# A change to a kernel

A Trainium2 kernel in raw Bass. Each change is traced through the code before it is run; then its result is given, and at the end why.

## The inputs

From the reference program:

~~~python
kernel_name = 'mk_xattn_ffn_d4_seqx_r4_f731e7'
~~~

The reference program's inputs, by name, type and shape:

~~~text
x: float32 [2, 1024, 256]
ctx_1024: float32 [2, 64, 256]
itok_BxS_8_8191: int32 [2, 1024]
itok_BxS2_1_8191: int32 [2, 64]
mask_BxSxS2_if1: int32 [2, 1024, 64]
L0_xattn_w_cq: float32 [256]
L0_xattn_b_cq: float32 []
L0_xattn_w_c: float32 [256]
L0_xattn_b_c: float32 []
L0_xattn_w_q: float32 [256]
L0_xattn_b_q: float32 []
L0_xattn_W_l: float32 [256, 1024]
L0_xattn_b_l: float32 [256]
L0_ffn_wqkv: float32 [2, 256, 1536]
L0_ffn_q_scale: float32 [2, 64]
L0_ffn_k_scale: float32 [2, 64]
L0_ffn_wo: float32 [2, 512, 256]
L0_ffn_ln_g: float32 [2, 256]
L0_ffn_ln_b: float32 [2, 256]
L0_ffn_w1: float32 [2, 256, 1364]
L0_ffn_b1: float32 [2, 1364]
L0_ffn_w2: float32 [2, 682, 256]
L0_ffn_b2: float32 [2, 256]
L1_ffn_w_router: float32 [8, 256]
L1_ffn_w_gate: float32 [512, 256]
L1_ffn_w_down: float32 [8, 256, 512]
L2_xattn_w_q: float32 [256, 256]
L2_xattn_b_q: float32 [256]
L2_xattn_w_k: float32 [256, 256]
L2_xattn_b_k: float32 [256]
L2_xattn_w_v: float32 [256, 256]
L2_xattn_b_v: float32 [256]
L2_xattn_w_o: float32 [256, 256]
L2_xattn_b_o: float32 [256]
L2_ffn_clip_x: float32 [1]
L2_ffn_clip_down: float32 [1]
L2_ffn_w_gate: float32 [704, 256]
L2_ffn_w_up: float32 [704, 256]
L2_ffn_w_down: float32 [256, 704]
L3_xattn_W_q: float32 [256, 256]
L3_xattn_W_k: float32 [256, 256]
L3_xattn_W_v: float32 [256, 256]
L3_xattn_W_o: float32 [256, 256]
L3_ffn_gate_w: float32 [256, 8]
L3_ffn_w1: float32 [8, 256, 512]
L3_ffn_w2: float32 [8, 512, 256]
~~~

## The kernel

This version passes the check below. Parts that the changes do not touch are left out, as marked.

~~~python
from contextlib import ExitStack
import numpy as np
import concourse.bass as bass
from concourse import mybir
ALU = mybir.AluOpType
ACT = mybir.ActivationFunctionType
AX = mybir.AxisListType
F32 = mybir.dt.float32
BF16 = mybir.dt.bfloat16
I32 = mybir.dt.int32
U32 = mybir.dt.uint32
P = 128
BATCH, SEQ, D = 2, 1024, 256
CTX = 64
DCH = D // P
TILES = SEQ // P
ALL_TILES = BATCH * TILES
EPS = 1e-5
MASKED = -1e30
LIFT = 16
class Signal:
    def __init__(self, sem):
        self.sem, self.base, self.per = sem, LIFT, 0
    def each(self, per):
        assert per <= LIFT
        self.per = per
    def at(self, turn, k=1):
        return turn * self.per + (self.base + k)
    def before(self, turn, k=1):
        return turn * self.per + (self.base + k - self.per)
    def close(self, turns=1):
        self.base += self.per * turns
class Chain:
    def __init__(self, sem):
        self.sem = sem
    def begin(self, engine):
        self.engine, self.n = engine, 0
        engine.sem_clear(self.sem)
    def link(self, instruction):
        self.n += 1
        instruction.then_inc(self.sem, 1)
        self.engine.wait_ge(self.sem, self.n)
# ... lines 43 to 48 left out
def flat(ap):
    return ap.rearrange("p a b -> p (a b)")
# ... lines 51 to 63 left out
        self.probs_ready = new("probs_ready")
        self.probsT_psum = new("probsT_psum")
        self.probsT_ready = new("probsT_ready")
        self.mix_psum = new("mix_psum")
        self.mix_ready = new("mix_ready")
        self.mixT_psum = new("mixT_psum")
        self.mixT_ready = new("mixT_ready")
        self.out_psum = new("out_psum")
        self.x_done = new("x_done")
# ... lines 73 to 87 left out
        self.kT_ready = new("kT_ready")
# ... lines 89 to 125 left out
        self.bias_added = new("bias_added")
# ... lines 127 to 135 left out
        self.scaled = new("scaled")
# ... lines 137 to 140 left out
def build(nc, dram, out):
    with ExitStack() as ctx:
        def sem(name):
            return ctx.enter_context(nc.semaphore(name))
        e = Env(nc, dram, out)
        sb = lambda name, shape, dt=F32: ctx.enter_context(nc.sbuf_tensor(name, shape, dt))
        e.psum = ctx.enter_context(nc.psum_tensor("banks", [P, 8, 512], F32))
        e.ps = [e.psum[:, i, :] for i in range(8)]
# ... lines 149 to 151 left out
        e.ident = sb("ident", [P, P])
# ... lines 153 to 155 left out
        e.ctxT = sb("ctxT", [P, DCH, BATCH, CTX])
        e.ctxT2 = sb("ctxT2", [P, DCH, BATCH, 2, CTX])
        e.ctx_tok = sb("ctx_tok", [P, BATCH, D])
# ... lines 159 to 168 left out
        e.chain = {n: Chain(sem(f"{n}_order")) for n in ("dve", "act", "pool", "pe")}
# ... lines 170 to 193 left out
def begin(per, *signals):
    for n in signals:
        n.each(per)
def end(turns, *signals):
    for n in signals:
        n.close(turns)
def stats_dve(e, v, it, b):
    s, dve, row = e.s, e.chain["dve"], tile_of(e.x, it, b)
# ... lines 202 to 224 left out
    both = in_group(e.mean_var, g)
# ... lines 226 to 241 left out
    for ch in range(DCH):
        mm = pe.transpose(e.ps[bank][:, ch * P:(ch + 1) * P], e.cs[:, b, ch * P:(ch + 1) * P], e.ident[:])
    mm.then_inc(s.cT_psum.sem, 1)
def copy_cT(e, act, it, b, bank, used):
# ... lines 246 to 248 left out
    e.nc.scalar.copy(flat(e.cT[:, b, :, :]), e.ps[bank][:, 0:D]).then_inc(s.cT_ready.sem, 1)
def turned_maximum_pe(e, pe, per_partition, one_row, n, bank):
    s = e.s
    pe.wait_ge(s.max_ready.sem, s.max_ready.at(0, 1))
    pe.transpose(e.ps[bank][0:n, 0:P], per_partition, e.ident[:]).then_inc(s.maxima_turned.sem, 1)
    pe.wait_ge(s.maximum_spread.sem, s.maximum_spread.at(0))
    pe.transpose(e.ps[bank][:, P:P + n], one_row, e.ident[0:n, 0:n]).then_inc(s.allreduce.sem, 1)
# ... lines 256 to 263 left out
        self.it, self.b, self.k = it, b, b + 1
        self.n = it * BATCH + b if isinstance(it, int) else None
def pipeline(engine, order, turns, width, item, first, step, cuts=None, wait=None, depth=3):
# ... lines 267 to 285 left out
def turns_of_tiles(engine, order, first, step, depth=3):
    pipeline(engine, order, TILES, 1, lambda it, n: it, first, step, depth=depth)
def tiles(engine, order, first, step, depth=3):
    pipeline(engine, order, TILES, BATCH, Tile, first, step, depth=depth)
# ... lines 290 to 294 left out
        for to, of in ahead.given:
# ... lines 296 to 298 left out
        sb = memory(e, ctx, "l0_ffn_in")
# ... lines 300 to 318 left out
class L0Xattn(Ahead):
    def __init__(self, e, ctx):
        sb = memory(e, ctx, "l0_xattn_in")
        self.w_l = sb("w_l", [P, 8, D])
# ... lines 323 to 325 left out
        super().__init__(e, "l0_xattn", ((e.ident, "ident"), (e.ctxT, "ctxT"), (self.wcol, "L0_w3"), (self.b3, "L0_b3")))
# ... lines 327 to 350 left out
def l0_xattn(e, given, x_loaded, ffn):
    nc, s, d, ps = e.nc, e.s, e.dram, e.ps
    with ExitStack() as ctx:
        sb = memory(e, ctx, "l0_xattn")
        w_l, wcol, b3, b_l = given.w_l, given.wcol, given.b3, given.b_l
# ... lines 356 to 358 left out
        c_all = sb("c_all", [P, ALL_TILES, D])
        cT_all, w_c = ffn.y, ffn.w_c
        nmax = sb("nmax", [P, ALL_TILES])
# ... lines 362 to 370 stand in the diff
        ngtop = sb("ngtop", [P, BATCH])
        b_att = sb("b_att", [P, ALL_TILES])
        b_att_sum = sb("b_att_sum", [P, BATCH])
        rden = sb("rden", [P, BATCH])
        q2c = sb("q2c", [P, BATCH, DCH])
        weighted = sb("weighted", [P, D])
        dve, act, pool = (e.chain[n] for n in ("dve", "act", "pool"))
# ... lines 378 to 388 stand in the diff
            @block.sync
            def _(sp):
                sp.dma_start(b_l[:], d["L0_b_l"].broadcast_to((P, D))).then_inc(e.loaded, 16)
                load(e, sp, (e.ctx_tok, "ctx_tok"), (w_l, "L0_W_l"), (e.ctxT2, "ctxT2"))
# ... lines 393 to 397 left out
            def _(pe):
                def queries():
                    pe.wait_ge(given.loaded, given.all)
                    for ch in range(DCH):
                        mm = pe.matmul(ps[OUT][0:1, 0:BATCH * CTX], wcol[:, ch, 2:3], e.ctxT[:, ch, :, :],
                                       start=ch == 0, stop=ch == DCH - 1)
                    mm.then_inc(s.prep_psum.sem, 1)
                def transposes(it):
                    pe.wait_ge(s.c_ready.sem, s.c_ready.at(it))
                    pe.wait_ge(s.cT_ready.sem, s.cT_ready.before(it))
                    for b in range(BATCH):
                        for ch in range(DCH):
                            mm = pe.transpose(ps[C_BANK][:, (b * DCH + ch) * P:(b * DCH + ch + 1) * P], e.cs[:, b, ch * P:(ch + 1) * P], e.ident[:])
                    mm.then_inc(s.cT_psum.sem, 1)
                def scores(it):
                    pe.wait_ge(s.cT_ready.sem, s.cT_ready.at(it))
                    pe.wait_ge(s.probs_ready.sem, s.probs_ready.before(it, 2))
                    pe.matmul(ps[SCORES][:, 0:BATCH * CTX], e.ones[:], q_bias[:], start=True, stop=False, skip_group_check=True)
                    for b in range(BATCH):
                        own = slice(b * CTX, (b + 1) * CTX)
                        for ch in range(DCH):
                            mm = pe.matmul(ps[SCORES][:, own], e.cT[:, b, ch, :], qcat[:, ch, b, :], start=False, stop=ch == DCH - 1,
# ... lines 420 to 451 stand in the diff
                    transposes(one)
                    pe.wait_ge(s.prep_ready.sem, s.prep_ready.at(0))
                    pe.wait_ge(s.ones_set.sem, s.ones_set.at(0))
                    scores(one)
                    transposes(two)
                    probs_transposed(one)
                    scores(two)
# ... lines 459 to 476 stand in the diff
                    act_.wait_ge(s.cT_psum.sem, s.cT_psum.at(it))
                    act_.wait_ge(s.scores_psum.sem, s.scores_psum.before(it))
                    act_.wait_ge(s.cT_kept.sem, s.cT_kept.before(it))
                    nc.scalar.copy(e.cT[:].rearrange("p b c n -> p (b c n)"), ps[C_BANK]).then_inc(s.cT_ready.sem, 1)
                def exp(it):
                    act_.wait_ge(s.max_ready.sem, s.max_ready.at(it))
                    act_.wait_ge(s.probsT_psum.sem, s.probsT_psum.before(it))
                    for b in range(BATCH):
                        nc.scalar.activation(a[:, b, :], ps[SCORES][:, b * CTX:(b + 1) * CTX], ACT.Exp,
                                             bias=nmax[:, bass.ds(it + b * TILES, 1)],
# ... lines 487 to 499 stand in the diff
                    exp(one)
# ... lines 501 to 515 stand in the diff
                    v.wait_ge(s.cT_psum.sem, s.cT_psum.before(it))
                    v.wait_ge(s.c_kept.sem, s.c_kept.before(it))
                    for b in range(BATCH):
                        k = it + b * TILES
                        c = v.tensor_scalar(e.cs[:, b, :], tile_of(e.x, it, b), flat(e.mean_var[:, bass.ds(k, 1), 0:1]),
                                            e.rstd[:, bass.ds(k, 1)], ALU.subtract, ALU.mult)
                    c.then_inc(s.c_ready.sem, 1)
                def maxima(it):
                    v.wait_ge(s.scores_psum.sem, s.scores_psum.at(it))
# ... lines 525 to 547 stand in the diff
                def queries():
                    v.wait_ge(given.loaded, given.all)
                    for ch in range(DCH):
                        v.tensor_scalar(qcat[:, ch, :, :], e.ctxT[:, ch, :, :], wcol[:, ch, 0:1],
# ... lines 552 to 555 left out
                    v.tensor_scalar(q_bias[0:1, :], ps[OUT][0:1, 0:BATCH * CTX], b_sum[0:1, 0:1], None, ALU.add)\
                     .then_inc(s.prep_ready.sem, 1)
                    v.tensor_copy(e.ident_bf[:], e.ident[:])
                def first(one, two, three):
                    v.memset(e.zero_eps[:, 0:1], 0.0)
                    dve.link(v.memset(e.zero_eps[:, 1:2], EPS))
                    stats(0)
                    queries()
                    v.wait_ge(s.ln_rstd.sem, s.ln_rstd.at(0, 1))
                    normal(one)
                    stats(1)
# ... lines 567 to 572 stand in the diff
                    maxima(two)
# ... lines 574 to 579 stand in the diff
                        normal(four)
# ... lines 581 to 587 stand in the diff
                p.memset(e.ones[:], 1.0).then_inc(s.ones_set.sem, 1)
                pool.link(p.memset(e.neg_half[:], -0.5))
                group_stats_pool(e, p, 0)
                for it in range(TILES):
                    p.wait_ge(s.c_ready.sem, s.c_ready.at(it))
                    p.tensor_copy(pair_of(c_all[:], it), e.cs[:]).then_inc(s.c_kept.sem, 1)
# ... lines 594 to 596 left out
                        p.wait_ge(e.loaded, e.loads)
                    p.wait_ge(s.cT_ready.sem, s.cT_ready.at(it))
                    p.tensor_copy(pair_of(cT_all[:], it), e.cT[:].rearrange("p b c n -> p b (c n)")).then_inc(s.cT_kept.sem, 1)
# ... lines 600 to 605 stand in the diff
            n.each(1)
        s.sums_psum.each(2)
        SPREAD = 32
        PARTS_OF_SUM = P // SPREAD
        with nc.Block(no_gpsimd_drain=True) as block:
            @block.vector
            def _(v):
# ... lines 613 to 618 left out
                v.tensor_copy(weighted[:], ps[1][:, 0:D]).then_inc(s.mix_ready.sem, 1)
                dve.link(v.reciprocal(rden[:], ps[0][:, 0:BATCH]))
# ... lines 621 to 623 left out
                for b in range(BATCH):
                    for ch in range(DCH):
                        v.scalar_tensor_tensor(w_c[:, b, ch, :], w_l[:, 6 + ch, :], q2c[:, b, ch:ch + 1],
                                               w_l[:, ch, :], ALU.mult, ALU.add)
            @block.scalar
            def _(act_):
# ... lines 630 to 633 left out
                ex.then_inc(s.probs_ready.sem, 1)
# ... lines 635 to 644 left out
            def _(pe):
                pe.wait_ge(s.cT_kept.sem, s.cT_kept.base)
                turned_maximum_pe(e, pe, top[:], gtop_row[:], BATCH, 2)
                pe.wait_ge(s.probs_ready.sem, s.probs_ready.at(0))
                pe.matmul(ps[0][:, 0:BATCH], e.ones[:], b_att_sum[:], start=True, stop=True)
                each = ALL_TILES // PARTS_OF_SUM
# ... lines 651 to 656 left out
                pe.wait_ge(s.mix_ready.sem, s.mix_ready.at(0))
                for ch in range(DCH):
                    for b in range(BATCH):
                        own = slice(b * P // BATCH, (b + 1) * P // BATCH)
# ... lines 661 to 665 left out
HEADS, DH = 8, 64
# ... lines 667 to 678 left out
    for at, first, n in ((0, 0, FULL), (FULL, HID, FULL), (2 * FULL, FULL, LAST), (2 * FULL + GATES_AT, HID + FULL, LAST)):
# ... lines 680 to 689 left out
class AttentionEnd:
# ... lines 691 to 705 left out
    def add(self, v, t):
        e, dve, own = self.e, self.e.chain["dve"], self.e.x[:, t::TILES, :]
# ... lines 708 to 715 left out
        v.tensor_tensor(e.mean_var[:, t::TILES, :], e.mean_var[:, t::TILES, :],
                        e.zero_eps[:].unsqueeze(1).broadcast_to((P, BATCH, 2)), ALU.add).then_inc(self.added.sem, 1)
# ... lines 718 to 721 left out
    def end(self):
        end(TILES, self.in_psum, self.added, self.rstd_ready)
def l0_ffn(e, ffn):
    nc, s, d, ps = e.nc, e.s, e.dram, e.psum
    dve, act, pool = (e.chain[n] for n in ("dve", "act", "pool"))
    with ExitStack() as ctx:
        sb = memory(e, ctx, "l0_ffn")
# ... lines 729 to 772 left out
        scaled = s.ln_rstd.base
        begin(4, s.ln_var, s.ln_rstd)
        begin(4 * FPAIRS, s.hid_psum, s.gate_ready, s.ff_ready)
        before = AttentionEnd(e, ffn)
# ... lines 777 to 784 left out
        SCORES, RDEN_T, MIXED, OUT, SHIFTED, H2_T = 2, 2, 3, 4, 4, 5
# ... lines 786 to 813 left out
        with nc.Block(no_gpsimd_drain=True) as block:
# ... lines 815 to 823 left out
            def _(p):
# ... lines 825 to 838 left out
                def widened(m):
                    p.wait_ge(s.rden_ready.sem, s.rden_ready.at(m.turn, m.k))
                    p.wait_ge(s.mixT_psum.sem, s.mixT_psum.at(m.turn, m.k - 1))
                    p.tensor_tensor(rden_wide[:].rearrange("p (h x) -> p h x", x=DH), rden[:, m.b, :].unsqueeze(2).broadcast_to((P, HEADS, DH)),
                                    e.ones[:, 0:1].unsqueeze(2).broadcast_to((P, HEADS, DH)), ALU.mult).then_inc(s.rden_wide.sem, 1)
# ... lines 844 to 870 left out
                def step(old, now, new, after):
                    if now:
                        widened(now)
                    if new:
                        norms(new)
                    if now:
                        shift_rstd(now)
                    if new:
                        q_norms(new)
                    if now:
                        bias_y1(now)
                    if old and old.closes and old.q > 0:
                        rstd_of(old.i, old.q - 1)
                    if old and old.closes and old.q == 3:
                        rstd_of(old.i, 3)
                layers(p, pool, lambda layer: None, opening, step)
            @block.tensor
            def _(pe):
# ... lines 889 to 911 left out
                def scores(m):
                    pe.wait_ge(s.qT_ready.sem, s.qT_ready.at(m.turn, m.k))
                    pe.wait_ge(s.kT_ready.sem, s.kT_ready.at(m.turn, m.k))
                    for g in range(2):
                        if g == 1:
                            pe.wait_ge(s.h2T_ready.sem, s.h2T_ready.at(m.turn, m.k - 1))
                        for half in range(2):
                            for n in range(2):
                                own, j = slice(n * DH, (n + 1) * DH), 2 * g + half
                                mm = pe.matmul(ps[:, SCORES + 2 * g + n, half * 2 * P:(half + 1) * 2 * P], qT[own, m.b, j, :],
                                               flat(kT[own, m.b, j, :, :]), start=True, stop=True, skip_group_check=True)
                                if half == 1:
                                    mm.then_inc(s.scores_psum.sem, 1)
                def probs_transposed(m):
                    for j in range(4):
                        pe.wait_ge(s.probs_ready.sem, s.probs_ready.at(m.turn, 4 * (m.k - 1) + j + 1))
# ... lines 928 to 931 left out
                def mixed(m):
# ... lines 933 to 936 left out
                    mm.then_inc(s.mixT_psum.sem, 1)
# ... lines 938 to 946 left out
                def attention_out(m):
                    pe.wait_ge(s.mix_ready.sem, s.mix_ready.at(m.turn, m.k))
# ... lines 949 to 951 left out
                    mm.then_inc(s.out_psum.sem, 1)
# ... lines 953 to 962 left out
                def ffn_up(m, pair):
# ... lines 964 to 970 left out
                    for j in (2 * pair, 2 * pair + 1):
                        for n in range(1 if j == FCH - 1 else 2):
                            at, to = n * FULL + j * P if j < FCH - 1 else 2 * FULL, (2 * (j % 2) + n) * P
                            for ch in range(DCH):
                                mm = pe.matmul(ps[:, HIDDEN[pair], to:to + P], w1[:, ch, at:at + P],
                                               h2T[:, ch, m.b, :], start=(j % 2, n, ch) == (0, 0, 0), stop=ch == DCH - 1,
                                               skip_group_check=True)
# ... lines 978 to 1054 left out
            def _(a):
# ... lines 1056 to 1066 left out
                def copy_hT(m):
# ... lines 1068 to 1073 left out
                    nc.scalar.copy(hT[:, m.b, 1 - m.odd, 1, 0:1], ps[:, Y_T, D - 1:D]).then_inc(s.hT_ready.sem, 1)
# ... lines 1075 to 1079 left out
                def copy_v(m):
                    a.wait_ge(s.v_psum.sem, s.v_psum.at(m.turn, m.k))
                    a.wait_ge(s.mixed_psum.sem, s.mixed_psum.at(m.turn, m.k - 2))
                    nc.scalar.copy(vv[:, m.b, m.odd, :], ps[:, V, :]).then_inc(s.v_ready.sem, 1)
                def copy_qT(m):
                    a.wait_ge(s.qkT_psum.sem, s.qkT_psum.at(m.turn, m.k))
                    a.wait_ge(s.scores_psum.sem, s.scores_psum.at(m.turn, 4 * (m.k - 2)))
                    nc.scalar.copy(flat(qT[:, m.b, :, :]), ps[:, Q_T, :]).then_inc(s.qT_ready.sem, 1)
                def probs(m):
                    for slot in range(HEADS):
# ... lines 1090 to 1093 left out
                        if slot % 2:
                            ex.then_inc(s.probs_ready.sem, 1)
                def copy_pT(m):
                    for j in range(2, 4):
                        a.wait_ge(s.probsT_psum.sem, s.probsT_psum.at(m.turn, 4 * (m.k - 1) + j + 1))
                        nc.scalar.copy(flat(pT[:, m.b, 4 * j:4 * j + 4, :]), ps[:, SCORES + j, :]).then_inc(s.pT_act.sem, 1)
                def copy_rdenT(m):
                    a.wait_ge(s.mixT_psum.sem, s.mixT_psum.at(m.turn, m.k))
                    a.wait_ge(s.mix_ready.sem, s.mix_ready.at(m.turn, m.k - 1))
                    nc.scalar.copy(flat(rdenT[:]), ps[:, RDEN_T, :]).then_inc(s.mixT_ready.sem, 1)
# ... lines 1104 to 1157 left out
            def _(v):
# ... lines 1159 to 1205 left out
                def copy_kT(m):
                    v.wait_ge(s.qkT_psum.sem, s.qkT_psum.at(m.turn, m.k))
                    v.wait_ge(s.scores_psum.sem, s.scores_psum.at(m.turn, 4 * (m.k - 2)))
                    v.tensor_copy(kT[:, m.b, :, m.odd, :], ps[:, K_T, :].rearrange("p (j n) -> p j n", j=4))\
                     .then_inc(s.kT_ready.sem, 1)
                def maxima(m):
# ... lines 1212 to 1216 left out
                    scaled = dve.mark(score_scale(0))
                    if m.q == 0:
                        scaled = dve.mark(v.tensor_copy(mask_now[:], flat(mask_even[:, bass.ds(m.i, 1), :])))
                    mask = mask32[:, 2, :] if m.odd else mask_now[:]
                    for j in range(4):
# ... lines 1222 to 1224 left out
                        scaled = after
# ... lines 1226 to 1266 left out
                def gated(m, pair):
# ... lines 1268 to 1270 left out
                    for j in (2 * pair, 2 * pair + 1):
                        col, of = 2 * DCH + j, 2 * (j % 2) * P
                        own = units(j)
# ... lines 1274 to 1369 left out
    for to, of in pairs:
# ... lines 1371 to 1375 left out
def l1_xattn(e, *following):
    nc, s, ps = e.nc, e.s, e.ps
    dve = e.chain["dve"]
    with ExitStack() as ctx:
        sb = memory(e, ctx, "l1_xattn")
# ... lines 1381 to 1384 left out
        rec = sb("a_rec", [P, BATCH])
        nmax = sb("nmax", [P, BATCH])
        aT = sb("aT", [P, P])
        two = (s.c_ready, s.cT_psum, s.cT_ready, s.scores_psum, s.max_ready, s.probs_ready, s.mix_psum, s.mix_ready, s.ln_var, s.ln_rstd)
        begin(2, *two)
        begin(1, s.probsT_psum, s.probsT_ready, s.mask_ready)
        with nc.Block(no_gpsimd_drain=True) as block:
# ... lines 1392 to 1396 left out
            def _(pe):
# ... lines 1398 to 1401 left out
                def scores(it):
                    for b in range(BATCH):
                        pe.wait_ge(s.cT_ready.sem, s.cT_ready.at(it, b + 1))
                        pe.wait_ge(s.probs_ready.sem, s.probs_ready.before(it, b + 1))
                        pe.matmul(ps[2 + b][:, 0:BATCH * CTX], e.ident_bf[:], mask[:, bass.ds(it, 1), :].broadcast_to((P, BATCH, CTX)),
                                  start=True, stop=False)
                        for ch in range(DCH):
                            mm = pe.matmul(ps[2 + b][:, 0:BATCH * CTX], e.cT[:, b, ch, :], flat(e.ctxT[:, ch, :, :]), start=False, stop=ch == DCH - 1)
                        mm.then_inc(s.scores_psum.sem, 1)
# ... lines 1411 to 1414 left out
                def mix(it):
                    pe.wait_ge(s.probsT_ready.sem, s.probsT_ready.at(it))
                    for b in range(BATCH):
                        own = slice(b * CTX, (b + 1) * CTX)
# ... lines 1419 to 1421 left out
                def first(new, after):
                    transposes(new)
                    scores(new)
                    transposes(after)
                def step(now, new, after):
                    probs_transposed(now)
                    if new is not None:
                        scores(new)
                    mix(now)
                    if after is not None:
                        transposes(after)
                turns_of_tiles(pe, e.chain["pe"], first, step)
            @block.scalar
            def _(act_):
                def copy(it):
                    for b in range(BATCH):
                        copy_cT(e, act_, it, b, b, s.scores_psum)
# ... lines 1439 to 1449 left out
                def first(new, after):
                    copy(new)
                    exp(new)
                    copy(after)
                def step(now, new, after):
                    copy_aT(now)
                    if new is not None:
                        exp(new)
                    if after is not None:
                        copy(after)
# ... lines 1460 to 1486 left out
                def first(new, after):
                    v.wait_ge(s.ln_rstd.sem, s.ln_rstd.base)
                    normal(new)
                    normal(after)
                    maxima(new)
                def step(now, new, after):
                    reciprocals(now)
                    if new is not None:
                        maxima(new)
                    if after is not None:
                        normal(after)
                    add(now)
# ... lines 1499 to 1511 left out
ITEMS = ALL_TILES * CHOICES
# ... lines 1513 to 1520 left out
    at = np.cumsum([0] + [len(r) for r in rows])
# ... lines 1522 to 1524 left out
        sb = memory(e, ctx, stage + "_in")
# ... lines 1526 to 1534 left out
class Plan:
    def __init__(self, e, ctx, stage, n_tiles, row_width):
        sb = memory(e, ctx, stage)
        self.c_all = sb("c_all", [P, ALL_TILES, D])
# ... lines 1539 to 1544 left out
        self.pairs = e.nc.dram_tensor(f"{stage}_pairs", (P * ITEMS, D), F32).ap()
# ... lines 1546 to 1548 left out
def route(e, ctx, stage, given, plan, n_tiles, w_gate=None, spare=None):
    nc, s, ps = e.nc, e.s, e.ps
    dve = e.chain["dve"]
    sb = memory(e, ctx, stage)
# ... lines 1553 to 1557 left out
    c_all, weights, rows = plan.c_all, plan.weights, plan.rows
# ... lines 1559 to 1604 left out
    with nc.Block(no_gpsimd_drain=True) as block:
# ... lines 1606 to 1627 left out
        def _(pe):
# ... lines 1629 to 1638 left out
            def logits(g):
                pe.wait_ge(s.cT_ready.sem, s.cT_ready.at(0, g + 1))
                for t in (2 * g, 2 * g + 1):
                    for ch in range(DCH):
                        mm = pe.matmul(ps[LOGITS][:, t * E8:t * E8 + P], cT[:, t, ch, :], given.router[:, ch, :], start=ch == 0, stop=ch == DCH - 1,
                                       skip_group_check=True)
# ... lines 1645 to 1683 left out
        def _(v):
# ... lines 1685 to 1772 left out
            for half in range(2):
                own = slice(half * ITEMS // 2, (half + 1) * ITEMS // 2)
# ... lines 1775 to 1792 left out
QCH = -(-QI // P)
# ... lines 1794 to 1798 left out
GU_PIECES = 4
class L2Ffn:
    def __init__(self, e, ctx):
        sb = memory(e, ctx, "l2_ffn_kept")
# ... lines 1803 to 1812 left out
        sb = memory(e, ctx, "l2_ffn_raw")
# ... lines 1814 to 1817 left out
class Quantiser:
    BANK = 6
    def __init__(self, e, ctx, ffn, raw):
        sb = memory(e, ctx, "l2_ffn_weights")
# ... lines 1822 to 1827 left out
    def begin(self):
        s = self.e.s
        begin(1, s.probs_ready, s.ones_set, s.inv_ready, s.scaled, s.clipped, s.prep_ready, s.prep_psum, s.up_w_ready)
    def end(self):
        s = self.e.s
        end(1, s.probs_ready, s.ones_set, s.inv_ready)
        end(PIECES, s.scaled, s.clipped, s.prep_ready, s.prep_psum, s.up_w_ready)
    def of_piece(self, k, gu, d):
        if k < GU_PIECES:
            own = slice(k * 2 * QCH // GU_PIECES, (k + 1) * 2 * QCH // GU_PIECES)
# ... lines 1838 to 1855 left out
        for ch in range(DCH):
# ... lines 1857 to 1870 left out
        of = self.of_piece(k, raw.w_gu, raw.w_d)
        first = k * 2 * QCH // GU_PIECES if k < GU_PIECES else 2 * QCH + k - GU_PIECES
# ... lines 1873 to 1877 left out
        of = self.of_piece(k, self.raw.w_gu, self.raw.w_d)
# ... lines 1879 to 1886 left out
        e, s, ps = self.e, self.e.s, self.e.ps
# ... lines 1888 to 1904 left out
        e, s, ps, ffn = self.e, self.e.s, self.e.ps, self.ffn
        v.wait_ge(s.prep_psum.sem, s.prep_psum.at(k))
        banks = e.psum[:, self.BANK:self.BANK + 2, :].rearrange("p a n -> p (a n)")
# ... lines 1908 to 1916 left out
def shared_hidden_experts(e, ctx, stage, plan, w_down, quantiser, diag):
    nc, s, ps = e.nc, e.s, e.ps
# ... lines 1919 to 1922 left out
    OUT = 3
    SCALED_FROM, CLIPPED_FROM, TURNED_FROM = 1, 4, 11
    DIAGONAL_AT, OF_ONE = (0, 1, 2, 3, 18, 19, 20, 21), ITEMS // 8
# ... lines 1926 to 1928 left out
    with nc.Block(no_gpsimd_drain=True) as block:
# ... lines 1930 to 1968 left out
        def _(v):
            dve.begin(v)
            quantiser.scales(v, dve)
            for t in range(n_tiles):
# ... lines 1973 to 1979 left out
                if t in DIAGONAL_AT:
                    at = DIAGONAL_AT.index(t) * OF_ONE
                    own = slice(at, at + OF_ONE)
# ... lines 1983 to 1999 left out
def own_experts(e, ctx, stage, plan, n_tiles, up_weight, down_weight):
    nc, s, ps = e.nc, e.s, e.ps
    dve = e.chain["dve"]
    sb = memory(e, ctx, stage)
    turns = n_tiles // WIDTH
    c_all, rows, pairs, expert_of, token, to_pair = plan.c_all, plan.rows, plan.pairs, plan.expert_of, plan.token, plan.to_pair
    row = sb("row", [P, WIDTH, D])
# ... lines 2007 to 2009 left out
    per = DCH * MOE_HID // D
# ... lines 2011 to 2013 left out
    three = (s.row_copied, s.rowT_psum, s.rowT_ready, s.up_psum, s.upT_ready, s.down_psum, s.y_copied, s.up_w_ready, s.y_free)
# ... lines 2015 to 2070 left out
            def first(new, after):
                row_transposed(new)
                row_transposed(after)
                up_product(new)
            def step(now, new, after):
                if new:
                    up_product(new)
                if after:
                    row_transposed(after)
                down_product(now)
# ... lines 2081 to 2095 left out
            def first(new, after):
                copy_rowT(new)
                copy_rowT(after)
                silu(new)
            def step(now, new, after):
                if new:
                    silu(new)
                if after:
                    copy_rowT(after)
                copy_y(now)
# ... lines 2106 to 2116 left out
            def first(new, after):
                copy_weights(new)
                copy_weights(after)
                copy_row(new)
                copy_row(after)
            def step(now, new, after):
                if after:
                    copy_row(after)
                    copy_weights(after)
# ... lines 2126 to 2129 left out
    nc, s, ps = e.nc, e.s, e.ps
# ... lines 2131 to 2234 left out
PARTS = 3
XH, XD = 16, 16
class Xattn(Ahead):
    def __init__(self, e, ctx, name, biased, before=None):
        sb = memory(e, ctx, name + "in")
# ... lines 2240 to 2258 left out
def cross_attention(e, name, biased, sink, given, *following):
    nc, s, ps = e.nc, e.s, e.ps
    dve, pool = e.chain["dve"], e.chain["pool"]
    with ExitStack() as ctx:
        sb = memory(e, ctx, name)
# ... lines 2264 to 2276 left out
        rec = sb("rec", [P, BATCH, XH])
# ... lines 2278 to 2297 left out
        two = (s.c_ready, s.cT_psum, s.cT_ready, s.scores_psum, s.max_ready, s.probs_ready, s.rden_ready, s.scaled, s.probsT_psum, s.probsT_ready,
               s.mixT_psum, s.mixT_ready, s.out_psum, s.x_done, s.ln_var, s.ln_rstd,
               s.q_psum, s.q_ready) + ((s.bias_added,) if biased else ())
        begin(1, *once)
        begin(2, s.prep_psum, *two)
        CQ, MO, SCORES, PROBS_T, KEYS, VALUES = 0, 1, 2, 6, 6, 7
# ... lines 2304 to 2397 left out
                def step(behind):
                    behind(queries, 2)
                    behind(projected, 5)
                    behind(probs_transposed, 4)
                    behind(scores, 2)
                    behind(transposed, 1)
                    behind(mix_transposed, 4)
# ... lines 2405 to 2438 left out
                def step(behind):
                    behind(exp, 3)
                    behind(copy_probsT, 4)
                    behind(copy_c, 1)
                    behind(copy_oT, 4)
                    behind(normal, 0)
                    behind(copy_qT, 1)
# ... lines 2446 to 2526 left out
                def step(behind):
                    behind(subtract, 3)
                    behind(stats, 6)
                    behind(add, 5)
                    behind(denominators, 3)
                    behind(maxima, 2)
# ... lines 2533 to 2552 left out
                def step(behind):
                    behind(scale, 3)
                    behind(rstd, 7)
                    if biased:
                        behind(add_bias, 0)
# ... lines 2558 to 2565 left out
    nc, s, ps = e.nc, e.s, e.ps
# ... lines 2567 to 2569 left out
        sb = memory(e, ctx, "l2_ffn")
        w_gu = sb("scratch", [P, 2 * QCH, D])
        amax = sb("amax", [P, ALL_TILES])
        one = sb("one_max", [P, 1])
# ... lines 2574 to 2577 left out
        c_all = sb("c_all", [P, ALL_TILES, D])
# ... lines 2579 to 2626 left out
        def unrolled(engine, order, turns, width, item, first, step, depth):
            order.begin(engine)
            items = [item(n // width, n % width) for n in range(turns * width)] + [None] * depth
            first(*items[0:depth - 1])
            for n in range(turns * width):
                step(*items[n:n + depth])
        def pairs(engine, order, first, step):
            unrolled(engine, order, TILES // 2, 2, Pair, first, step, 3)
        two = (s.scaled, s.clipped, s.c_ready, s.cT_psum, s.cT_ready, s.h_max)
# ... lines 2636 to 2657 left out
                def first(new, after):
                    transposes(new)
                def step(now, new, after):
                    if new:
                        transposes(new)
                    hidden(now)
# ... lines 2664 to 2666 left out
                def copy(m):
                    act_.wait_ge(s.cT_psum.sem, s.cT_psum.at(m.turn, m.k))
                    act_.wait_ge(s.hidden_psum.sem, s.hidden_psum.before(m.turn, QCH * m.k))
                    nc.scalar.copy(xqT[:, m.slot, :, :, :].rearrange("p b c n -> p (b c n)"), ps[m.slot]).then_inc(s.cT_ready.sem, 1)
# ... lines 2671 to 2676 left out
                def first(new, after):
                    copy(new)
                def step(now, new, after):
                    if new:
                        copy(new)
                    gates(now)
# ... lines 2683 to 2699 left out
                def first(new, after):
                    clip(new)
                    clip(after)
                def step(now, new, after):
                    if after:
                        clip(after)
                    product(now)
                    largest(now)
# ... lines 2708 to 2717 left out
                def first(new, after):
                    scale(new)
                    scale(after)
                    rounded(new)
                    rounded(after)
                def step(now, new, after):
                    if after:
                        scale(after)
                        rounded(after)
# ... lines 2727 to 2766 left out
                def first(zero, one, two, three):
                    scale(zero)
                    scale(one)
                    rounded(zero)
                    scale(two)
                    rounded(one)
                    scale(three)
                def step(zero, one, two, three, four):
                    if two:
                        rounded(two)
                    if four:
                        scale(four)
# ... lines 2779 to 2787 left out
                def first(zero, one, two, three):
                    down(zero)
                    down(one)
                def step(zero, one, two, three, four):
                    if two:
                        down(two)
# ... lines 2794 to 2808 left out
                def first(zero, one, two, three):
                    clip(zero)
                    clip(one)
                    scaled_out(zero)
                    clip(two)
                def step(zero, one, two, three, four):
                    if one:
                        scaled_out(one)
                    stats(zero)
                    if three:
                        clip(three)
# ... lines 2820 to 2832 left out
                def first(zero, one, two, three):
                    add(zero)
                def step(zero, one, two, three, four):
                    if one:
                        add(one)
                    rstd(zero)
# ... lines 2839 to 2853 left out
    one = np.float32
# ... lines 2855 to 2860 left out
    both = lambda w: np.stack([w * scale, w / scale], 1)
# ... lines 2862 to 2885 left out
    columns = lambda l: np.concatenate([f["L0_ffn_ln_g"][l], f["L0_ffn_ln_b"][l], padded(f["L0_ffn_b1"][l, :HID]),
                                        padded(f["L0_ffn_b1"][l, HID:])]).reshape(-1, P).T
# ... lines 2888 to 2894 left out
    own, before, none = np.where(k <= q, 0, MASKED), np.where(k >= q, 0, MASKED), np.full((P, P), MASKED)
# ... lines 2896 to 2938 left out
~~~

## The check

Each version is built for the chip and then run in the instruction-level simulator with its race detector on. The run must end, and the outputs must be finite and agree with the reference within bounds. A version can fail by a data race, a semaphore race, a deadlock, NaN or inf, wrong values, a read of memory that it has not written, or a refusal by the build. The simulator fills memory that was never written with NaN and refuses most reads of bytes that still belong to an earlier tile.

## Change 1, to the kernel above

~~~diff
--- before.py
+++ after.py
@@ -362,9 +362,10 @@
         a = sb("a", [P, 2, CTX])
         a_sum = sb("a_sum", [P, ALL_TILES])
         a_rec = sb("a_rec", [P, 2])
-        aT = sb("aT", [P, P])
-        uv = sb("uv", [P, 2, 2, D])
-        uvT = sb("uvT", [P, 2, 4, P])
+        aT = sb("aT", [P, 2, P])
+        ctx_w = sb("ctx_w", [P, D])
+        cu = sb("cu", [P, BATCH, D])
+        cuT = sb("cuT", [P, BATCH * DCH, P])
         top = sb("top", [P, BATCH])
         gtop = sb("gtop", [BATCH, 1])
         gtop_row = sb("gtop_row", [BATCH, P])
@@ -378,11 +379,18 @@
         begin(1, s.prep_psum, s.prep_ready, s.ones_set)
         begin(GROUPS, s.ln_var, s.ln_rstd)
         both = (s.c_kept, s.cT_kept, s.c_ready, s.cT_psum, s.cT_ready, s.scores_psum, s.max_ready, s.probsT_psum, s.probsT_ready,
-                s.mix_ready, s.out_psum, s.x_done, s.bias_added)
-        each = (s.probs_ready, s.mix_psum, s.mixT_psum, s.mixT_ready)
+                s.mix_ready, s.out_psum, s.x_done, s.bias_added, s.mixT_psum, s.mixT_ready, s.scaled)
+        each = (s.probs_ready, s.mix_psum)
+        begin(2, s.kT_ready)
         begin(1, *both)
         begin(2, *each)
-        C_BANK, SCORES, MIX, MIX_T, OUT, PROBS_T = 0, 1, 2, 4, 6, 7
+        C_BANK, SCORES, MIX, MIX_T, OUT, PROBS_T = 0, 1, 2, 4, 5, 7
+        def unrolled(engine, order, first, step):
+            order.begin(engine)
+            each_tile = [*range(TILES), None, None, None]
+            first(*each_tile[0:3])
+            for n in range(TILES):
+                step(*each_tile[n:n + 4])
         e.loads += 16
         pair_of = lambda buf, it: buf.rearrange("p (b t) n -> p b t n", b=BATCH)[:, :, bass.ds(it, 1), :].rearrange("p b t n -> p b (t n)")
         with nc.Block(no_gpsimd_drain=True) as block:
@@ -420,32 +428,37 @@
                                            skip_group_check=True)
                     mm.then_inc(s.scores_psum.sem, 1)
                 def probs_transposed(it):
-                    pe.wait_ge(s.probs_ready.sem, s.probs_ready.at(it, 2))
+                    pe.wait_ge(s.scaled.sem, s.scaled.at(it))
                     pe.wait_ge(s.probsT_ready.sem, s.probsT_ready.before(it))
                     pe.transpose(ps[PROBS_T][:, 0:P], flat(a[:]), e.ident[:]).then_inc(s.probsT_psum.sem, 1)
+                def folded():
+                    for ch in range(DCH):
+                        mm = pe.matmul(ps[MIX_T][:, 0:D], e.ctxT[:, ch, :, :], w_l[:, 2 + ch, :], start=ch == 0, stop=ch == DCH - 1)
+                    mm.then_inc(s.kT_ready.sem, 1)
                 def mix(it):
                     pe.wait_ge(s.probsT_ready.sem, s.probsT_ready.at(it))
                     pe.wait_ge(s.mix_ready.sem, s.mix_ready.before(it))
                     for b in range(BATCH):
                         own = slice(b * CTX, (b + 1) * CTX)
-                        pe.matmul(ps[MIX + b][:, 0:D], aT[own, :], e.ctx_tok[own, b, :], start=True, stop=True)\
+                        pe.matmul(ps[MIX + b][:, 0:D], aT[own, it % 2, :], e.ctx_tok[own, b, :], start=True, stop=True)\
                           .then_inc(s.mix_psum.sem, 1)
                 def mix_transposed(it):
                     pe.wait_ge(s.mix_ready.sem, s.mix_ready.at(it))
+                    pe.wait_ge(s.mixT_ready.sem, s.mixT_ready.before(it))
                     for b in range(BATCH):
-                        pe.wait_ge(s.mixT_ready.sem, s.mixT_ready.before(it, b + 1))
-                        for k in range(4):
-                            mm = pe.transpose(ps[MIX_T + b][:, k * P:(k + 1) * P],
-                                              uv[:, b, k // 2, (k % 2) * P:(k % 2 + 1) * P], e.ident[:])
-                        mm.then_inc(s.mixT_psum.sem, 1)
+                        for ch in range(DCH):
+                            k = b * DCH + ch
+                            mm = pe.transpose(ps[MIX_T][:, k * P:(k + 1) * P], cu[:, b, ch * P:(ch + 1) * P], e.ident[:])
+                    mm.then_inc(s.mixT_psum.sem, 1)
                 def project(it):
                     pe.wait_ge(s.x_done.sem, s.x_done.before(it))
                     for b in range(BATCH):
-                        pe.wait_ge(s.mixT_ready.sem, s.mixT_ready.at(it, b + 1))
-                        own = slice(b * D, (b + 1) * D)
-                        for k in range(4):
-                            mm = pe.matmul(ps[OUT][:, own], uvT[:, b, k, :], w_l[:, 2 + k, :], start=(b, k) == (0, 0), stop=k == 3,
-                                           skip_group_check=True)
+                        own = slice(b * CTX, (b + 1) * CTX)
+                        pe.matmul(ps[OUT + b][:, 0:D], aT[own, it % 2, :], ctx_w[own, :], start=True, stop=False)
+                    pe.wait_ge(s.mixT_ready.sem, s.mixT_ready.at(it))
+                    for b in range(BATCH):
+                        for ch in range(DCH):
+                            mm = pe.matmul(ps[OUT + b][:, 0:D], cuT[:, b * DCH + ch, :], w_l[:, 4 + ch, :], start=False, stop=ch == DCH - 1)
                     mm.then_inc(s.out_psum.sem, 1)
                 def first(one, two, three):
                     queries()
@@ -459,18 +472,20 @@
                     transposes(three)
                     pe.wait_ge(e.loaded, e.loads)
                     mix(one)
+                    folded()
+                    pe.wait_ge(s.kT_ready.sem, s.kT_ready.at(0, 2))
                 def step(one, two, three, four):
+                    if three is not None:
+                        scores(three)
                     if two is not None:
                         probs_transposed(two)
-                    if three is not None:
-                        scores(three)
                     mix_transposed(one)
                     if four is not None:
                         transposes(four)
                     if two is not None:
                         mix(two)
                     project(one)
-                turns_of_tiles(pe, e.chain["pe"], first, step, depth=4)
+                unrolled(pe, e.chain["pe"], first, step)
             @block.scalar
             def _(act_):
                 def copy_c(it):
@@ -487,13 +502,16 @@
                                              accum_out=a_sum[:, bass.ds(it + b * TILES, 1)]).then_inc(s.probs_ready.sem, 1)
                 def copy_aT(it):
                     act_.wait_ge(s.probsT_psum.sem, s.probsT_psum.at(it))
-                    act_.wait_ge(s.mix_psum.sem, s.mix_psum.before(it, 2))
-                    nc.scalar.copy(aT[:], ps[PROBS_T][:, 0:P]).then_inc(s.probsT_ready.sem, 1)
-                def copy_uvT(it):
+                    if it >= 2:
+                        act_.wait_ge(s.out_psum.sem, s.out_psum.at(it - 2))
+                    nc.scalar.copy(aT[:, it % 2, :], ps[PROBS_T][:, 0:P]).then_inc(s.probsT_ready.sem, 1)
+                def copy_ctx_w():
+                    act_.wait_ge(s.kT_ready.sem, s.kT_ready.at(0))
+                    nc.scalar.copy(ctx_w[:], ps[MIX_T][:, 0:D]).then_inc(s.kT_ready.sem, 1)
+                def copy_cuT(it):
                     act_.wait_ge(s.out_psum.sem, s.out_psum.before(it))
-                    for b in range(BATCH):
-                        act_.wait_ge(s.mixT_psum.sem, s.mixT_psum.at(it, b + 1))
-                        nc.scalar.copy(flat(uvT[:, b, :, :]), ps[MIX_T + b][:, :]).then_inc(s.mixT_ready.sem, 1)
+                    act_.wait_ge(s.mixT_psum.sem, s.mixT_psum.at(it))
+                    nc.scalar.copy(flat(cuT[:]), ps[MIX_T]).then_inc(s.mixT_ready.sem, 1)
                 def first(one, two, three):
                     copy_c(one)
                     copy_c(two)
@@ -501,15 +519,16 @@
                     copy_aT(one)
                     copy_c(three)
                     exp(two)
+                    copy_ctx_w()
                 def step(one, two, three, four):
                     if two is not None:
                         copy_aT(two)
-                    copy_uvT(one)
+                    copy_cuT(one)
                     if four is not None:
                         copy_c(four)
                     if three is not None:
                         exp(three)
-                turns_of_tiles(act_, act, first, step, depth=4)
+                unrolled(act_, act, first, step)
             @block.vector
             def _(v):
                 def normal(it):
@@ -525,23 +544,21 @@
                     v.tensor_reduce(nmax[:].rearrange("p (b t) -> p b t", b=BATCH)[:, :, bass.ds(it, 1)],
                                     ps[SCORES][:, 0:BATCH * CTX].rearrange("p (b n) -> p b n", b=BATCH), AX.X, ALU.max, negate=True)\
                      .then_inc(s.max_ready.sem, 1)
+                def divide(it):
+                    v.wait_ge(s.probs_ready.sem, s.probs_ready.at(it, 2))
+                    dve.link(v.reciprocal(a_rec[:].unsqueeze(2), a_sum[:].rearrange("p (b t) -> p b t", b=BATCH)[:, :, it:it + 1]))
+                    v.tensor_tensor(a[:], a[:], a_rec[:].unsqueeze(2).broadcast_to((P, BATCH, CTX)), ALU.mult).then_inc(s.scaled.sem, 1)
                 def mixed(it):
-                    v.wait_ge(s.probs_ready.sem, s.probs_ready.at(it, 2))
-                    for b in range(BATCH):
-                        rec = v.reciprocal(a_rec[:, b:b + 1], a_sum[:, bass.ds(it + b * TILES, 1)])
-                    dve.link(rec)
-                    v.wait_ge(s.mixT_psum.sem, s.mixT_psum.before(it, 2))
-                    for b in range(BATCH):
-                        v.wait_ge(s.mix_psum.sem, s.mix_psum.at(it, b + 1))
-                        u = v.tensor_scalar(uv[:, b, 0, :], ps[MIX + b][:, 0:D], a_rec[:, b:b + 1], None, ALU.mult)
-                    dve.link(u)
+                    v.wait_ge(s.mixT_psum.sem, s.mixT_psum.before(it))
+                    v.wait_ge(s.mix_psum.sem, s.mix_psum.at(it, 2))
                     v.wait_ge(s.c_kept.sem, s.c_kept.at(it))
-                    v.tensor_tensor(uv[:, :, 1, :], uv[:, :, 0, :], pair_of(c_all[:], it), ALU.mult).then_inc(s.mix_ready.sem, 1)
+                    v.tensor_tensor(cu[:], e.psum[:, MIX:MIX + BATCH, 0:D], pair_of(c_all[:], it).rearrange("p b (t n) -> p b t n", t=1)[:, :, 0, :], ALU.mult)\
+                     .then_inc(s.mix_ready.sem, 1)
                 def add(it):
                     v.wait_ge(s.out_psum.sem, s.out_psum.at(it))
                     v.wait_ge(s.bias_added.sem, s.bias_added.at(it))
                     x = pair_of(e.x[:], it)
-                    v.tensor_tensor(x, ps[OUT].rearrange("p (b n) -> p b n", b=BATCH), x, ALU.add).then_inc(s.x_done.sem, 1)
+                    v.tensor_tensor(x, e.psum[:, OUT:OUT + BATCH, 0:D], x, ALU.add).then_inc(s.x_done.sem, 1)
                 def stats(g):
                     v.wait_ge(x_loaded[g], 16)
                     group_stats_dve(e, v, g)
@@ -567,6 +584,7 @@
                     normal(two)
                     stats(2)
                     maxima(one)
+                    divide(one)
                     v.wait_ge(s.ln_rstd.sem, s.ln_rstd.at(0, 2))
                     normal(three)
                     stats(3)
@@ -574,6 +592,8 @@
                     mixed(one)
                     v.wait_ge(s.ln_rstd.sem, s.ln_rstd.at(0, GROUPS))
                 def step(one, two, three, four):
+                    if two is not None:
+                        divide(two)
                     if three is not None:
                         maxima(three)
                     if four is not None:
@@ -581,7 +601,7 @@
                     if two is not None:
                         mixed(two)
                     add(one)
-                turns_of_tiles(v, dve, first, step, depth=4)
+                unrolled(v, dve, first, step)
             @block.gpsimd
             def _(p):
                 pool.begin(p)
@@ -600,6 +620,7 @@
                     p.tensor_tensor(pair_of(e.x[:], it), pair_of(e.x[:], it), b_l[:].unsqueeze(1).broadcast_to((P, BATCH, D)), ALU.add)\
                      .then_inc(s.bias_added.sem, 1)
         end(TILES, *both, *each)
+        end(1, s.kT_ready)
         end(1, s.prep_psum, s.prep_ready, s.ones_set, s.ln_var, s.ln_rstd)
         s.max_ready.each(2)
         for n in (s.allreduce, s.maxima_turned, s.maximum_spread, s.probs_ready, s.mix_ready):
~~~

### Trace

1. The hunks in order.
- Buffers: `aT` becomes [P,2,P]; `ctx_w`, `cu` and `cuT` replace `uv` and `uvT`.
- Signals: `mixT_psum`, `mixT_ready` and `scaled` move to one count per tile; `kT_ready` gets two counts; `OUT` moves from 6 to 5 (banks 5 and 6); `unrolled` is new.
- PE: `probs_transposed` waits on `scaled`; `folded` writes bank 4; `mix_transposed` uses bank 4 alone; `project` adds `aT`×`ctx_w` and `cuT`×`w_l[4+ch]` into `OUT+b`.
- PE `first` gains `folded`; `step` puts `scores(three)` ahead of `probs_transposed(two)`.
- ACT: `copy_aT` writes slot `it % 2`; `copy_ctx_w` and `copy_cuT` are new.
- DVE: `divide` is new; `mixed` writes `cu` from banks 2 and 3; `add` reads banks 5 and 6.
- `end(1, s.kT_ready)` closes the new counts.

2. Values. The old term was (softmax·ctx)·`w_l[2:4]`. `folded` gives `ctx_w[(b n), :]` = ctx·`w_l[2:4]`, with the 128 columns of `e.ctxT[:, ch, :, :]` ordered b then n. `aT` is the transpose of `flat(a)`, so its rows are also (b n), and `own` picks the same 64 rows on both operands. `divide` normalises `a` before the transpose, so the mix is already u and `cu` = u·c meets `w_l[:, 4 + ch, :]`, the old k = 2, 3. The algebra agrees.

3. Order of the streams in step n. PE: scores(n+2), probs_transposed(n+1), mix_transposed(n), transposes(n+3), mix(n+1), project(n). ACT: copy_aT(n+1), copy_cuT(n), copy_c(n+3), exp(n+2). DVE: divide(n+1), maxima(n+2), normal(n+3), mixed(n+1), add(n).

4. Is there a cycle? In `first`: scores(0), maxima(0), exp(0), divide(0), probs_transposed(0), scores(1), copy_aT(0), mix(0), folded, then `copy_ctx_w` after exp(1), which needs maxima(1) and `probsT_psum.before(1)`; both come earlier. DVE `mixed(0)` needs only mix(0). In step 0, scores(2) needs copy_c(2) and exp(1), both in ACT `first`. probs_transposed(1) needs divide(1), the first item of DVE step 0. transposes(3) needs normal(3), which follows maxima(2) and so scores(2), earlier on PE. exp(2) needs `probsT_psum.before(2)`, that is probs_transposed(1). copy_aT(2) in step 1 needs project(0), the end of PE step 0. Step 7 holds only mix_transposed(7), project(7), copy_cuT(7), add(7). Every wait points backwards.

5. `kT_ready`, base B: `folded` gives B+1, ACT waits `at(0)` = B+1 and gives B+2, PE waits `at(0, 2)` = B+2. The second increment follows the first by that wait, so each value has one source. `end(1, ...)` adds 2. `scaled` rises 8 times and `end(TILES, *both)` adds 8; `mixT_psum` and `mixT_ready` likewise rise once per tile.

6. Buffer `a`. exp(it) writes, divide(it) waits `probs_ready.at(it, 2)`, the transpose waits `scaled.at(it)`, and exp(it+1) waits `probsT_psum.before(it+1)`, the transpose of tile it. The chain is closed at each link. `a_rec`: `dve.link` orders the reciprocal before the product. The next reciprocal follows `probs_ready.at(it+1, 2)`, which descends from `scaled(it)`. `a_sum` is written by the instruction that raises `probs_ready`.

7. Bank 1 under the new PE order. scores(n+2) waits `probs_ready.before(it, 2)`, both halves of exp(n+1), which waited `max_ready` of maxima(n+1). Both readers of bank 1 are finished.

8. `aT` slots. copy_aT(it) overwrites slot `it % 2`, read by mix(it-2) and project(it-2). The wait `out_psum.at(it - 2)` is raised by the last matmul of project(it-2); the Trainium skill, "PSUM — Partial Sum Buffer", states that matmuls complete in program order, so mix(it-2) is covered too. Tiles 0 and 1 fill fresh slots. project(it) reads after mix(it) waited `probsT_ready.at(it)`.

9. Bank 4. `folded` writes after `e.loaded` (for `w_l`); PE holds at B+2 until ACT has read it, so mix_transposed(0) comes later. mix_transposed(it) waits `mixT_ready.before(it)`, the copy of tile it-1. `cu` is rewritten after `mixT_psum.before(it)`; `cuT` after `out_psum.before(it)` and read after `mixT_ready.at(it)`. All 512 columns (k = 0..3) are written before `ps[MIX_T]` is copied.

10. Row tiles. In `project`, b = 0 uses rows 0-63 into bank 5 and b = 1 rows 64-127 into bank 6, so the two 64-row tiles never share a bank. Then full 128-row matmuls accumulate into banks 5 and 6. Could the 64-row write and the 128-row write to one bank overlap? `pe.wait_ge(s.mixT_ready...)` lies between them but does not depend on their completion. The Trainium skill, "PSUM — Partial Sum Buffer", names the collision for different row tiles of one tiling mode; a full-array matmul occupies the same rows as the 64-row one, and the skill does not say how a change of tiling mode behaves. The case named as a fault is not the one printed; some risk remains. Accumulation bits: each `start=True` clears only its own bank across all four quadrants (M = 128), so no group clears another's bits.

11. A neighbouring pair: mix(n+1) ends with rows 64-127 into bank 3, project(n) opens with rows 0-63 into bank 5. Different banks. `folded` after mix(0) targets bank 4.

12. Banks 5 and 6 against DVE. `queries` writes bank 5 row 0; DVE reads it and raises `prep_ready`, which PE awaits before scores(0), long before project(0). project(it) waits `x_done.before(it)`, add(it-1). add waits `out_psum.at(it)`. Banks 2 and 3: mix(it) waits `mix_ready.before(it)`; `mixed` waits `mix_psum.at(it, 2)`, both matmuls.

13. Operands. `mixed` and `add` each take one PSUM input; the middle dimension steps 512 elements within the partition, inside the tensor `e.psum`. `pair_of(c_all[:], it)` is [P,2,256]; the rearrange with t = 1 and index 0 returns [P,2,256]. `a_rec[:].unsqueeze(2)` and the `a_sum` slice are both [P,2,1]. `unrolled` passes Python integers, so `it % 2`, `it >= 2` and `it:it + 1` are static. `folded` passes the three-dimensional `e.ctxT[:, ch, :, :]` as the stationary operand; it is contiguous over 128 elements, but the builder's acceptance of that shape is in no printed line.

14. Removed waits. `mixed` lost `probs_ready.at(it, 2)`, now in `divide`, and no longer reads `a_rec`. `copy_aT` lost `mix_psum.before`, replaced in step 8. `unrolled` calls `order.begin` once; the DVE chain then counts 1 + 8 links plus those of `stats` and `queries`, whose linked lines are left out, against 17 per-tile links before. SBUF: old 128+1024+1024 floats, new 256+256+512+512, a decrease.

15. Weighing. No printed line gives a certain fault. The riskiest new access is the accumulation of 128-row matmuls onto the 64-row groups in banks 5 and 6; `ps[OUT + b]` gives each row tile its own bank, which closes the collision the skill names. The second risk is a refusal of the stationary operand in `folded`. The version is expected to pass.

Verdict before the run: it passes the check (chance of passing: 70 in 100).

### Result

The version passed the check.

## Why change 1 passed

A near version failed with a data race:

~~~text
PsumBankConflict: PSUM bank conflict (core 0): PE WRITE(banks) and the earlier PE WRITE(banks) both use PSUM bank 5, partitions 0-31, and nothing orders them: the earlier instruction is PE instruction #30 and engine PE is only synchronized with PE instructions through #29. PSUM collision: two Tensor Engine matmuls from different row tiles (stationary operands at SBUF partitions 0 and 64, tiling mode 64x128) write the same PSUM bank quadrant (partitions 0-127 and 0-127) without ordering. The PE array runs different row tiles of one tiling mode concurrently; on trn2 this is NRT error 1004 (PSUM_COLLISION) at 4 or more fp32 columns per matmul and silently wrong sums at 1-2 columns.
[cut]
~~~

From that version to this one (the hunks that bear on the fault; 3 others are left out):

~~~diff
--- before.py
+++ after.py
@@ -442,14 +441,6 @@
                     for b in range(BATCH):
                         own = slice(b * CTX, (b + 1) * CTX)
-                        pe.matmul(ps[MIX + b][:, 0:D], aT[own, :], e.ctx_tok[own, b, :], start=True, stop=True)\
+                        pe.matmul(ps[MIX + b][:, 0:D], aT[own, it % 2, :], e.ctx_tok[own, b, :], start=True, stop=True)\
                           .then_inc(s.mix_psum.sem, 1)
-                def mix_projected(it):
-                    if it >= 2:
-                        pe.wait_ge(s.x_done.sem, s.x_done.at(it - 2))
-                    for b in range(BATCH):
-                        own = slice(b * CTX, (b + 1) * CTX)
-                        mm = pe.matmul(ps[OUT + it % 2][:, b * D:(b + 1) * D], aT[own, :], ctx_w[own, :], start=b == 0, stop=False,
-                                       skip_group_check=True)
-                    mm.then_inc(s.mix_psum.sem, 1)
                 def mix_transposed(it):
                     pe.wait_ge(s.mix_ready.sem, s.mix_ready.at(it))
@@ -461,9 +452,12 @@
                     mm.then_inc(s.mixT_psum.sem, 1)
                 def project(it):
+                    pe.wait_ge(s.x_done.sem, s.x_done.before(it))
+                    for b in range(BATCH):
+                        own = slice(b * CTX, (b + 1) * CTX)
+                        pe.matmul(ps[OUT + b][:, 0:D], aT[own, it % 2, :], ctx_w[own, :], start=True, stop=False)
                     pe.wait_ge(s.mixT_ready.sem, s.mixT_ready.at(it))
                     for b in range(BATCH):
                         for ch in range(DCH):
-                            mm = pe.matmul(ps[OUT + it % 2][:, b * D:(b + 1) * D], cuT[:, b * DCH + ch, :], w_l[:, 4 + ch, :], start=False,
-                                           stop=ch == DCH - 1, skip_group_check=True)
+                            mm = pe.matmul(ps[OUT + b][:, 0:D], cuT[:, b * DCH + ch, :], w_l[:, 4 + ch, :], start=False, stop=ch == DCH - 1)
                     mm.then_inc(s.out_psum.sem, 1)
                 def first(one, two, three):
@@ -481,5 +475,4 @@
                     folded()
                     pe.wait_ge(s.kT_ready.sem, s.kT_ready.at(0, 2))
-                    mix_projected(one)
                 def step(one, two, three, four):
                     if three is not None:
@@ -492,5 +485,4 @@
                     if two is not None:
                         mix(two)
-                        mix_projected(two)
                     project(one)
                 unrolled(pe, e.chain["pe"], first, step)
@@ -566,5 +559,5 @@
                     v.wait_ge(s.bias_added.sem, s.bias_added.at(it))
                     x = pair_of(e.x[:], it)
-                    v.tensor_tensor(x, ps[OUT + it % 2].rearrange("p (b n) -> p b n", b=BATCH), x, ALU.add).then_inc(s.x_done.sem, 1)
+                    v.tensor_tensor(x, e.psum[:, OUT:OUT + BATCH, 0:D], x, ALU.add).then_inc(s.x_done.sem, 1)
                 def stats(g):
                     v.wait_ge(x_loaded[g], 16)
~~~

The change adds matmuls that contract over 64 rows only: `aT[own, it % 2, :]` against `ctx_w[own, :]`, with `own` starting at partition 0 for b = 0 and 64 for b = 1. These are two row tiles. The Trainium skill, "PSUM — Partial Sum Buffer", states that different row tiles may not write one bank at the same time; the message states this for different row tiles of one tiling mode that write the same PSUM bank quadrant without ordering.

The near version broke it in `mix_projected`: both b wrote `ps[OUT + it % 2][:, b * D:(b + 1) * D]`, one bank with disjoint columns, back to back with no wait. For tile 0 that is bank 5, as in the message, which names stationary partitions 0 and 64 and tiling mode 64x128. The pair is these two matmuls: no other printed matmuls of this block bring stationary operands at partitions 0 and 64 into one bank, and 29 matmuls and transposes of PE `first` come before them, which agrees with #30 in the message.

This version writes `ps[OUT + b][:, 0:D]`: row tile 0 goes to bank 5, row tile 64 to bank 6. `mix` has the same two row tiles and is protected by `ps[MIX + b]`. With the bank no longer alternating by tile, `x_done.before(it)` holds `project(it)` until `add(it-1)` has read both banks through `e.psum[:, OUT:OUT + BATCH, 0:D]`.

The 128-row matmuls that follow into the same banks drew no report in the simulator; no run on the chip is shown.

The trace in hindsight. Step 10 decided it, with step 15: `ps[OUT + b]` gives each 64-row tile its own bank.

Step 4 is false in "DVE `mixed(0)` needs only mix(0)": `mixed` also waits `c_kept.at(it)`, which the copy on `p` raises after `c_ready`; that wait points backwards too.

Step 14 is false in "against 17 per-tile links before". The old `mixed` held two `dve.link` calls per tile, 2 × 8 = 16; the seventeenth is the one `dve.link` printed in `first` itself, and how the old loop restarted the chain rests on the left-out lines of `pipeline`.

The result settles step 13's doubt: the build accepts `e.ctxT[:, ch, :, :]` as the stationary operand. It settles step 10's doubt on 128-row writes after 64-row writes for the simulator, not for the chip. Step 9 rested on the left-out body of `load` for `w_l`; step 2 rested on what `e.ctx_tok` and `e.ctxT` hold, which the printed lines do not show.

To carry over. When a change adds matmuls of one tiling mode whose operands are partition slices starting at 0 and 64, check that each slice writes its own PSUM bank or bank quadrant, or that a wait on the first matmul's completion or an explicit drain lies between them; disjoint columns of one bank do not keep two row tiles apart.
